# A change to a kernel

A Trainium2 kernel in raw Bass. Each change is traced through the code before it is run; then its result is given, and at the end why.

## The inputs

The reference program's inputs, by name, type and shape:

~~~text
x: float32 [4096, 512]
adj: float32 [4096, 4096]
L0_gnn_W: float32 [512, 512]
L0_gnn_b: float32 [512]
L0_gnn_src_proj: float32 [1, 8, 64]
L0_gnn_trg_proj: float32 [1, 8, 64]
L1_gnn_Wks: float32 [8, 512, 64]
L1_gnn_Wqs: float32 [8, 512, 64]
L1_gnn_Wvs: float32 [8, 512, 64]
L1_gnn_Wo: float32 [8, 64, 512]
~~~

## The kernel

This version passes the check below. Parts that the changes do not touch are left out, as marked.

~~~python
import math
from contextlib import ExitStack
import concourse.bass as bass
from concourse import mybir
F32 = mybir.dt.float32
F16 = mybir.dt.float16
BF16 = mybir.dt.bfloat16
ALU = mybir.AluOpType
ACT = mybir.ActivationFunctionType
AX = mybir.AxisListType
P = 128
N = 4096
F = 512
H = 8
D = 64
HP = H // 2
NT = N // P
KC = F // P
QB = 512
NB = N // QB
SUB = QB // P
EPS = 1e-5
G_RING = 8
P_RING = 8
DEN = 32
QUAD = P // DEN
QK_SCALE = 256.0
W_SCALE = 256.0
H_SCALE = 16.0
# ... lines 30 to 35 stand in the diff
def layer0_project(nc, T, DR):
    with ExitStack() as ctx:
        def sb(name, shape, dt=F32):
            return ctx.enter_context(nc.sbuf_tensor(name, shape, dt))
        def pb(name, shape, dt=F32):
            return ctx.enter_context(nc.psum_tensor(name, shape, dt))
        def sem(name):
            return ctx.enter_context(nc.semaphore("a_" + name))
        rows = [sb(f"a_rows{s}", [P, N]) for s in range(SUB)]
        xg = sb("a_xg", [P, SUB, F])
        h = sb("a_h", [P, SUB, F])
        hT = sb("a_hT", [P, 2, KC, QB], F16)
        wT = sb("a_wT", [P, KC, F])
        wS = sb("a_wS", [P, 2, KC, F], F16)
        wn = sb("a_wn", [P, KC, F])
        pj = sb("a_pj", [P, KC, 2 * H])
        wpj = sb("a_wpj", [P, KC, 2 * H])
        wpjS = sb("a_wpjS", [P, 2, KC, 2 * H], F16)
        bcol = sb("a_bcol", [P, KC])
        bias = sb("a_bias", [P, F])
        bp = sb("a_bp", [2 * H, 1])
        stats = sb("a_stats", [P, SUB, 6])
        mv = sb("a_mv", [P, SUB, 2])
        std = sb("a_std", [P, SUB])
        rstd = sb("a_rstd", [P, SUB])
        nmr = sb("a_nmr", [P, SUB])
        eps = sb("a_eps", [P, 1])
# ... lines 63 to 68 stand in the diff
        small = pb("a_small", [P, 3, P])
        tq = small[:, 0, 0:SUB * 2 * H].rearrange("p (s k) -> p s k", s=SUB)
        setup, amp = small[:, 1, 0:KC * 2 * H], small[0:NT, 2, :]
        s_passed = sem("waits_passed")
        s_w = sem("w_in")
        s_row = [sem(f"row_in{s}") for s in range(SUB)]
        s_x = [sem(f"x_in{s}") for s in range(SUB)]
        s_rank = sem("row_ranked")
# ... lines 77 to 83 stand in the diff
        s_std = sem("std")
        s_norm = sem("norm")
        s_h = sem("h")
# ... lines 87 to 92 left out
        s_tq = sem("t_columns")
        s_wv = sem("wv")
        s_r = sem("r")
# ... lines 96 to 101 stand in the diff
        block = ctx.enter_context(nc.Block())
        @block.sync
        def _(sp):
            sp.dma_start(T["identf"][:, :], DR["identf"]).then_inc(s_w, 16)
            sp.dma_start(T["identb"][:, :], DR["identb"]).then_inc(s_w, 16)
# ... lines 107 to 110 left out
            sp.dma_start(bias[:, :], DR["b"].partition_broadcast(P)).then_inc(s_w, 16)
            sp.sem_inc(s_rank, SUB)
            with sp.Fori(0, NB) as g:
                for s in range(SUB):
                    sp.wait_ge(s_rank, g * SUB + (s + 1))
                    sp.dma_start(rows[s][:, :], DR["adj"][bass.ds(g * QB + s * P, P), :]).then_inc(s_row[s], 16)
            sp.wait_ge(s_am, 1)
            sp.dma_start(DR["amax"].rearrange("(t p) -> t p", p=P), am_row[:, :]).then_inc(s_amout, 16)
            sp.wait_ge(s_amout, 16)
        def load_x(pool, g):
            for s in range(SUB):
                wait_apart(pool, s_h, g * SUB + (s + 1), s_passed)
                pool.dma_start(xg[:, s, :], DR["x"][bass.ds(g * QB + s * P, P), :]).then_inc(s_x[s], 16)
        def in_blocks(eng, body):
            with eng.Fori(0, NB - 1) as g:
                body(g, False)
            body(NB - 1, True)
        @block.gpsimd
        def _(pool):
# ... lines 130 to 138 stand in the diff
            dve.wait_ge(s_set, 1)
            nc.vector.tensor_copy(wpj[:, :, :], setup.rearrange("p (c k) -> p c k", c=KC)).then_inc(s_setc, 1)
            dve.wait_ge(s_set, 2)
            nc.vector.tensor_copy(bp[:, :], setup[0:2 * H, 0:1]).then_inc(s_setc, 1)
            dve.wait_ge(s_wh, 1)
            nc.vector.scalar_tensor_tensor(out=wS[:, 1, :, :], in0=wT[:, :, :], scalar=W_SCALE, in1=wS[:, 0, :, :],
                                           op0=ALU.mult, op1=ALU.subtract).then_inc(s_ws, 1)
            dve.wait_ge(s_wh, 2)
            nc.vector.scalar_tensor_tensor(out=wpjS[:, 1, :, :], in0=wpj[:, :, :], scalar=W_SCALE, in1=wpjS[:, 0, :, :],
                                           op0=ALU.mult, op1=ALU.subtract).then_inc(s_ws, 1)
            def bn(g, s):
                dve.wait_ge(s_x[s], g * 16 + 16)
                nc.vector.bn_stats(stats[:, s, :], xg[:, s, :]).then_inc(s_chain, 1)
            def aggregate(g):
                wait_apart(dve, s_chain, g * (SUB + 1) + SUB, s_passed)
                for s in range(SUB):
                    nc.vector.bn_aggr(mv[:, s, :], stats[:, s, :]).then_inc(s_mv, 1)
            def norm(g):
                dve.wait_ge(s_std, g + 1)
                nc.vector.reciprocal(rstd[:, :], std[:, :]).then_inc(s_chain, 1)
                dve.wait_ge(s_chain, g * (SUB + 1) + (SUB + 1))
                nc.vector.scalar_tensor_tensor(out=nmr[:, :], in0=mv[:, :, 0], scalar=-1.0, in1=rstd[:, :],
                                               op0=ALU.mult, op1=ALU.mult).then_inc(s_norm, 1)
            def rank(g, s):
                dve.wait_ge(s_row[s], g * 16 + 16)
# ... lines 164 to 172 stand in the diff
            norm(0)
            def body(g, last):
                for c in range(KC):
                    dve.wait_ge(s_hTh, g * KC + (c + 1))
                    nc.vector.scalar_tensor_tensor(out=hT[:, 1, c, :], in0=tp[c % 2][:, :], scalar=H_SCALE, in1=hT[:, 0, c, :],
                                                   op0=ALU.mult, op1=ALU.subtract).then_inc(s_hT, 1)
                rank(g, 0)
                if not last:
                    for s in range(SUB):
                        bn(g + 1, s)
# ... lines 183 to 194 stand in the diff
                rank(g, 3)
            in_blocks(dve, body)
            dve.wait_ge(s_amp, 1)
            nc.vector.tensor_copy(am_row[:, :], amp).then_inc(s_am, 1)
        @block.scalar
        def _(act):
            act.wait_ge(s_w, 16 * 7)
            nc.scalar.activation(wS[:, 0, :, :], wT[:, :, :], ACT.Copy, scale=W_SCALE).then_inc(s_wh, 1)
            act.wait_ge(s_setc, 2)
# ... lines 204 to 209 stand in the diff
            def relu(g):
                act.wait_ge(s_norm, g + 1)
                for s in range(SUB):
                    nc.scalar.activation(h[:, s, :], xg[:, s, :], ACT.Relu, bias=nmr[:, s:s + 1],
                                         scale=rstd[:, s:s + 1]).then_inc(s_h, 1)
            root(0)
            relu(0)
            def body(g, last):
                for c in range(KC):
                    act.wait_ge(s_tp, g * KC + (c + 1))
                    nc.scalar.activation(hT[:, 0, c, :], tp[c % 2][:, :], ACT.Copy, scale=H_SCALE).then_inc(s_hTh, 1)
                act.wait_ge(s_stp, g + 1)
                nc.scalar.activation(st[:, :], stp[:, :], ACT.Identity, bias=bp[:, :],
                                     scale=1.0 / (W_SCALE * H_SCALE)).then_inc(s_st, 1)
                act.wait_ge(s_rout, g * 16 + 16)
                act.wait_ge(s_st, g + 1)
# ... lines 226 to 235 stand in the diff
            in_blocks(act, body)
            act.wait_ge(s_rout, 16 * NB + 16)
        @block.tensor
        def _(pe):
            pe.wait_ge(s_w, 16 * 7)
            for c in range(KC):
                for k in range(KC):
                    mm = nc.tensor.matmul(setup[:, c * 2 * H:(c + 1) * 2 * H], wn[:, k, c * P:(c + 1) * P], pj[:, k, :],
                                          start=(k == 0), stop=(k == KC - 1), skip_group_check=True)
            mm.then_inc(s_set, 1)
            pe.wait_ge(s_setc, 1)
            for k in range(KC):
                mm = nc.tensor.matmul(setup[0:2 * H, 0:1], pj[:, k, :], bcol[:, k:k + 1],
                                      start=(k == 0), stop=(k == KC - 1))
            mm.then_inc(s_set, 1)
            pe.sem_inc(s_hT, 2)
            pe.sem_inc(s_v, SUB)
            pe.wait_ge(s_ws, 2)
            def body(g, last):
                for c in range(KC):
# ... lines 256 to 258 left out
                    for s in range(SUB):
                        mm = nc.tensor.transpose(tp[c % 2][:, s * P:(s + 1) * P], h[:, s, c * P:(c + 1) * P],
                                                 T["identf"][:, :])
                    mm.then_inc(s_tp, 1)
                pe.wait_ge(s_hT, g * KC + KC + 2)
                for c in range(KC):
                    for i, j in TERMS:
                        mm = nc.tensor.matmul(stp[:, :], wpjS[:, i, c, :], hT[:, j, c, :],
                                              start=(c == 0 and i == j == 0), stop=(c == KC - 1 and i == 1))
                mm.then_inc(s_stp, 1)
                for s in range(SUB):
                    pe.wait_ge(s_v, g * SUB + (s + 1))
                    for c in range(KC):
                        for i, j in TERMS:
                            mm = nc.tensor.matmul(vp[s][:, :], hT[:, i, c, s * P:(s + 1) * P], wS[:, j, c, :],
                                                  start=(c == 0 and i == j == 0), stop=(c == KC - 1 and i == 1))
                    mm.then_inc(s_vp, 1)
                    if s == 1:
                        wait_apart(pe, s_st, g + 1, s_passed)
                        for u in range(SUB):
                            mm = nc.tensor.transpose(tq[:, u, :], st[:, u * P:(u + 1) * P], T["identf"][0:2 * H, 0:2 * H])
                        mm.then_inc(s_tq, 1)
            in_blocks(pe, body)
# ... lines 282 to 309 stand in the diff
        def pb(name, shape, dt=F32):
# ... lines 311 to 557 stand in the diff
    PAIRS = 2 * HP
    with ExitStack() as ctx:
        def sb(name, shape, dt=F32):
            return ctx.enter_context(nc.sbuf_tensor(name, shape, dt))
        def pb(name, shape, dt=F32):
            return ctx.enter_context(nc.psum_tensor(name, shape, dt))
        def sem(name):
            return ctx.enter_context(nc.semaphore("c_" + name))
        xg = sb("c_xg", [P, SUB, F])
        h = sb("c_h", [P, SUB, F])
        hT = sb("c_hT", [P, 2, KC, QB], F16)
        W = [sb(f"c_w{x}", [P, KC, F]) for x in "qkv"]
        WS = [sb(f"c_w{x}S", [P, 2, KC, F], F16) for x in "qkv"]
# ... lines 571 to 581 left out
        vp = [pb(f"c_vp{i}", [P, F]) for i in range(2)]
        s_passed = sem("waits_passed")
        s_w = sem("w_in")
        s_x = [sem(f"x_in{s}") for s in range(SUB)]
        s_chain = sem("vector_chain")
# ... lines 587 to 602 left out
        s_v = sem("v_split")
# ... lines 604 to 625 left out
        def in_blocks(eng, body):
            with eng.Fori(0, NB - 1) as g:
                body(g, False)
            body(NB - 1, True)
# ... lines 630 to 660 left out
            def body(g, last):
                for c in range(KC):
                    dve.wait_ge(s_hTh, g * KC + (c + 1))
                    nc.vector.scalar_tensor_tensor(out=hT[:, 1, c, :], in0=tp[c][:, :], scalar=H_SCALE, in1=hT[:, 0, c, :],
                                                   op0=ALU.mult, op1=ALU.subtract).then_inc(s_hT, 1)
                for j in range(PAIRS):
                    dve.wait_ge(s_hi, g * PAIRS + (j + 1))
                    nc.vector.scalar_tensor_tensor(out=lo[:, j % RING, :], in0=qp[j % 2][:, :], scalar=UNSCALE,
                                                   in1=hi[:, j % RING, :], op0=ALU.mult, op1=ALU.subtract).then_inc(s_lo, 1)
                    if not last and j < SUB:
                        bn(g + 1, j)
                    if not last and j == SUB:
                        aggregate(g + 1)
                    if not last and j == SUB + 1:
                        norm(g + 1)
                for s in range(SUB):
                    dve.wait_ge(s_vh, g * SUB + (s + 1))
                    nc.vector.scalar_tensor_tensor(out=vt[:, s, :, 1, :], in0=vp[s % 2][:, :].rearrange("p (h k) -> p h k", h=HP),
                                                   scalar=UNSCALE, in1=vt[:, s, :, 0, :], op0=ALU.mult,
                                                   op1=ALU.subtract).then_inc(s_v, 1)
# ... lines 681 to 698 left out
            def body(g, last):
                for c in range(KC):
                    act.wait_ge(s_tp, g * KC + (c + 1))
                    nc.scalar.activation(hT[:, 0, c, :], tp[c][:, :], ACT.Copy, scale=H_SCALE).then_inc(s_hTh, 1)
                for j in range(PAIRS):
                    act.wait_ge(s_qout[j % RING], g * (32 * PAIRS // RING) + 32 * (j // RING + 1))
                    act.wait_ge(s_qp, g * PAIRS + (j + 1))
                    nc.scalar.activation(hi[:, j % RING, :], qp[j % 2][:, :], ACT.Copy, scale=UNSCALE).then_inc(s_hi, 1)
                    if not last and j == SUB:
                        root(g + 1)
                act.wait_ge(s_vout, g * (16 * SUB) + 16 * SUB)
                for s in range(SUB):
                    act.wait_ge(s_vp, g * SUB + (s + 1))
                    nc.scalar.activation(vt[:, s, :, 0, :], vp[s % 2][:, :].rearrange("p (h k) -> p h k", h=HP), ACT.Copy,
                                         scale=UNSCALE).then_inc(s_vh, 1)
                    if not last:
                        relu(g + 1, s)
# ... lines 716 to 748 left out
def layer1_attention(nc, T, DR):
    TILES = 2 * HP * NT
    PAIR = 2 * NT
    STEPS = HP * NT
    LAG = 2
    F_RING, H_RING = 4, 8
    H_STEPS = H_RING // 2
    GROUPS = 4
    PER = NT // GROUPS
    MC = N // QB
    GUARDS = 2 * SUB * MC
    CW = 1024
# ... lines 761 to 764 left out
    MASK_OPS = 1 + SUB * ROW_OPS
    FIRST_G, LAST_G = 5, 29
    MT_STEP = 10
    COPY_STEP, SPREAD_STEP, WO_STEP, STORE_STEP = LAG, 3, 11, 28
# ... lines 769 to 787 left out
    AHEAD = NT - MT_STEP
# ... lines 789 to 817 left out
    def by_pool(t):
        return t % F_RING in POOL_SLOTS
    def split_count(t):
        return sum(by_pool(k) == by_pool(t) for k in range(t + 1))
    with ExitStack() as ctx:
        def sb(name, shape, dt=F32):
            return ctx.enter_context(nc.sbuf_tensor(name, shape, dt))
        def pb(name, shape, dt=F32):
            return ctx.enter_context(nc.psum_tensor(name, shape, dt))
        def sem(name):
            return ctx.enter_context(nc.semaphore("d_" + name))
        KA = sb("d_KA", [P, 2, 2, N], F16)
        KB = sb("d_KB", [P, 2, N], F16)
        V = sb("d_V", [P, NT, 2, P], F16)
        QA = sb("d_QA", [P, 2, 2, QB], F16)
        QL = sb("d_QL", [P, 2, 2, QB], F16)
        MR = sb("d_MR", [P, SUB, N], BF16)
        MT = sb("d_MT", [P, NT, QB], BF16)
        stage = sb("d_stage", [P, 2, CW])
# ... lines 837 to 839 left out
        PH = sb("d_PH", [P, H_RING, QB], F16)
        PL = sb("d_PL", [P, H_RING, QB], F16)
# ... lines 842 to 845 left out
        dT = sb("d_dT", [P, QB])
# ... lines 847 to 857 left out
        acc = pb("d_acc", [P, QB])
        den = pb("d_den", [P, QB])
# ... lines 860 to 862 left out
        s_passed = sem("waits_passed")
# ... lines 864 to 869 left out
        s_stage = [sem(f"adj_in{i}") for i in range(2)]
# ... lines 871 to 875 left out
        s_P = sem("exp_done")
        s_low = sem("low_by_vector")
        s_lowp = sem("low_by_gpsimd")
        s_used = sem("steps_used")
        s_G = sem("guard_scores")
# ... lines 881 to 888 left out
        s_rb = sem("reciprocal")
        s_oN = sem("normalised")
        s_x = sem("x1_in")
# ... lines 892 to 938 left out
            def store(nb):
                wait_apart(sp, s_m1, nb * M1_USES + (M1_USES + 1), s_passed)
                sp.dma_start(DR["out"][bass.ds(nb * QB, QB), :].rearrange("(s p) f -> p s f", p=P), xr[:, :, :]).then_inc(s_out, 16)
                wait_apart(sp, s_out, nb * 16 + 16, s_passed)
# ... lines 943 to 1007 left out
            def copy_acc(nb, hp):
                act.wait_ge(s_used, nb * STEPS + ((hp + 1) * NT + H_STEPS))
                nc.scalar.activation(oN[:, hp, :], acc[:, :], ACT.Copy).then_inc(s_ac, 1)
# ... lines 1011 to 1056 left out
                nc.vector.tensor_scalar(brow[:, :], T["amax"][:, bass.ds(nb * SUB, SUB)], 1.0, -1.0,
                                        ALU.max, ALU.add).then_inc(s_mk, 1)
# ... lines 1059 to 1072 left out
                nc.vector.tensor_tensor(dblk[:, s, :], dblk[:, s, :], T["identf"][:, :], ALU.max).then_inc(s_mk, 1)
# ... lines 1074 to 1101 left out
            def reciprocal(nb, hp, k):
                dve.wait_ge(s_m1w, nb * M1_USES + (hp + 2))
                ins = nc.vector.reciprocal(rb[:, k * P:(k + 1) * P], misc1[:, k * P:(k + 1) * P])
                ins.then_inc(s_m1 if k == SUB - 1 else s_rb, 1)
# ... lines 1106 to 1114 left out
            def finish(nb, hp, mb):
                if mb == COPY_STEP:
                    copy_den(nb, hp)
                if recip_step(hp) <= mb < recip_step(hp) + SUB:
                    reciprocal(nb, hp, mb - recip_step(hp))
                if mb == recip_step(hp) + SUB:
                    normalise(nb, hp)
                s = (mb - WO_STEP - 2) // 3
                if hp == HP - 1 and (mb - WO_STEP - 2) % 3 == 0 and 0 <= s < SUB:
                    add_rows(nb, s)
# ... lines 1125 to 1168 left out
        def _(pe):
# ... lines 1170 to 1203 left out
            def products(nb, step):
# ... lines 1205 to 1222 left out
                for i in range(QUAD):
                    x, half = divmod(i, 2)
                    mm = nc.tensor.matmul(den[i * DEN:(i + 1) * DEN, :], scale1[:, :], (PH, PL)[half][:, (2 * step + x) % H_RING, :],
# ... lines 1226 to 1231 left out
            def project_out(nb, s):
# ... lines 1233 to 1235 left out
                for c in range(HP):
                    mm = nc.tensor.matmul(misc1[:, :], oN[:, c, s * P:(s + 1) * P], wo[:, c, :],
                                          start=(c == 0), stop=(c == HP - 1))
                mm.then_inc(s_m1w, 1)
            def finish(nb, hp, mb):
                if mb == SPREAD_STEP:
                    spread_den(nb, hp)
                s = (mb - WO_STEP) // 3
                if hp == HP - 1 and (mb - WO_STEP) % 3 == 0 and 0 <= s < SUB:
                    project_out(nb, s)
# ... lines 1246 to 1254 left out
            def body(nb, first):
                for hp in range(HP):
                    uses = nb * M0_USES + M0_START
                    for mb in range(NT):
                        step = hp * NT + mb
# ... lines 1260 to 1268 left out
                        if hp == 0 and mb >= AHEAD - 1:
                            at = 0 if mb < AHEAD else m0_index["mask", 0, mb - AHEAD] + 1
                            pe.wait_ge(s_m0, uses + at)
                        if mb % PER == 0:
                            pe.wait_ge(s_KB[mb // PER], nb * (32 * HP) + 32 * (hp + 1))
                        guards = list(guards_of(mb))
                        it, par, count = nb * HP + (hp + 1), (hp + 1) % 2, nb * 2 + (hp + 1) // 2
# ... lines 1276 to 1299 left out
            with pe.Fori(0, NB - 1) as i:
                body(i + 1, False)
            for step in range(STEPS - LAG, STEPS):
                products(NB - 1, step)
            for mb in range(NT):
                finish(NB - 1, HP - 1, mb)
def build(nc, DR):
    with ExitStack() as ctx:
        def sb(name, shape, dt=F32):
            return ctx.enter_context(nc.sbuf_tensor(name, shape, dt))
        T = {
            "identf": sb("identf", [P, P]), "identb": sb("identb", [P, P], BF16),
            "amax": sb("amax", [P, NT]),
        }
# ... lines 1314 to 1321 stand in the diff
        layer1_attention(nc, T, DR)
_SCRATCH = [("amax", (N,), F32), ("r", (H, N), F32), ("x1", (N, F), F32), ("v1", (HP, N, 2 * P), F16),
            ("qh", (F, N), F16), ("ql", (F, N), F16), ("kh", (F, N), F16), ("kl", (F, N), F16)]
def kernel(**inputs):
# ... lines 1326 to 1329 left out
    proj = np.zeros((F, 2 * H), np.float32)
    for hd in range(H):
        proj[hd * D:(hd + 1) * D, hd] = a["L0_gnn_src_proj"][0, hd]
        proj[hd * D:(hd + 1) * D, H + hd] = a["L0_gnn_trg_proj"][0, hd]
    arrays = {
        "x": a["x"], "adj": a["adj"], "adjT": a["adj"].T, "W0": a["L0_gnn_W"], "W0T": a["L0_gnn_W"].T,
# ... lines 1336 to 1345 left out
    DR = {k[3:]: nc.dram_tensor(k, v.shape, mybir.dt.from_np(v.dtype), kind="ExternalInput").ap() for k, v in arrays.items()}
# ... lines 1347 to 1350 left out
~~~

## The check

Each version is built for the chip and then run in the instruction-level simulator with its race detector on. The run must end, and the outputs must be finite and agree with the reference within bounds. A version can fail by a data race, a semaphore race, a deadlock, NaN or inf, wrong values, a read of memory that it has not written, or a refusal by the build. The simulator fills memory that was never written with NaN and refuses most reads of bytes that still belong to an earlier tile. The race detector takes semaphore waits and drains, with what follows from them, as order. Queue order serves between TensorE's matmuls and transposes, except in the row-tile case below; on another engine it does not order a compute instruction's write after an earlier compute instruction's read, whatever the distance. It also counts as data races, when nothing orders them, two engines on one PSUM bank and 32-partition quadrant, reads included; two matmuls from different row tiles of one tiling mode into one bank and quadrant; and two Pool instructions in which different Q7 cores both read or both write the same 16 partitions, the cores being counted from each operand's start partition. A wait on an engine's compute instruction covers its earlier compute instructions. Most reads of SBUF or PSUM bytes last written under another tensor's name are refused, padding included.

## Change 1, to the kernel above

~~~diff
--- before.py
+++ after.py
@@ -30,6 +30,7 @@
 TERMS = ((0, 0), (0, 1), (1, 0))
 C_ROW = 4096.0
 CREDIT = 2 * HP * NT
+T_FLOOR = -70.0
 def wait_apart(eng, sem, value, passed):
     eng.wait_ge(sem, value)
     eng.sem_inc(passed, 1)
@@ -63,6 +64,8 @@
         st = sb("a_st", [2 * H, QB])
         r_sb = sb("a_r", [H, QB])
         am_row = sb("a_am_row", [NT, P])
+        tc = sb("a_tc", [P, SUB, H])
+        tz = sb("a_tz", [P, SUB, H])
         tp = [pb(f"a_tp{i}", [P, QB]) for i in range(2)]
         vp = [pb(f"a_vp{i}", [P, F]) for i in range(SUB)]
         stp = pb("a_stp", [2 * H, QB])
@@ -77,7 +80,7 @@
         s_wh = sem("weights_high")
         s_ws = sem("weights_split")
         s_hTh = sem("hT_high")
-        s_nv = sem("nv_done")
+        s_tc = sem("t_clamped")
         s_chain = sem("vector_chain")
         s_eps = sem("eps")
         s_mv = sem("variance")
@@ -96,6 +99,7 @@
         s_rout = sem("r_stored")
         s_vp = sem("v_psum")
         s_v = sem("v_done")
+        s_vw = sem("v_weighted")
         s_amp = sem("amax_transposed")
         s_am = sem("amax_row")
         s_amout = sem("amax_stored")
@@ -130,9 +134,17 @@
             pool.memset(eps[:, :], EPS).then_inc(s_eps, 1)
             pool.sem_inc(s_h, SUB)
             load_x(pool, 0)
+            def weigh_v(g, s):
+                pool.wait_ge(s_v, g * SUB + (s + 1 + SUB))
+                rows = T["V"][:, bass.ds(g * SUB + s, 1), :, :].rearrange("p a h k -> p (a h) k")
+                nc.gpsimd.tensor_tensor(rows[:, :, 0:D], rows[:, :, 0:D], rows[:, :, D:D + 1].to_broadcast([P, H, D]),
+                                        ALU.mult).then_inc(s_vw, 1)
             def body(g, last):
                 if not last:
                     load_x(pool, g + 1)
+                pool.wait_ge(s_wv, g * 2 + 4)
+                for s in range(SUB):
+                    weigh_v(g, s)
             in_blocks(pool, body)
         @block.vector
         def _(dve):
@@ -164,9 +176,18 @@
                 nc.vector.reduce_max(T["amax"][:, bass.ds(g * SUB + s, 1)], rows[s][:, :], AX.X).then_inc(s_rank, 1)
             def store_v(g, s):
                 dve.wait_ge(s_vp, g * SUB + (s + 1))
-                nc.vector.scalar_tensor_tensor(out=T["V"][:, bass.ds(g * SUB + s, 1), :].rearrange("p a n -> p (a n)"),
-                                               in0=vp[s][:, :], scalar=1.0 / (W_SCALE * H_SCALE), in1=bias[:, :],
+                rows = T["V"][:, bass.ds(g * SUB + s, 1), :, :].rearrange("p a h k -> p (a h) k")
+                nc.vector.scalar_tensor_tensor(out=rows[:, :, 0:D], in0=vp[s][:, :].rearrange("p (h k) -> p h k", h=H),
+                                               scalar=1.0 / (W_SCALE * H_SCALE),
+                                               in1=bias[:, :].rearrange("p (h k) -> p h k", h=H),
                                                op0=ALU.mult, op1=ALU.add).then_inc(s_v, 1)
+            def clamp_t(g):
+                dve.wait_ge(s_tq, g + 1)
+                dve.wait_ge(s_wv, g * 2 + 2)
+                nc.vector.tensor_scalar(tc[:, :, :], tq[:, :, H:2 * H], T_FLOOR, None, ALU.max).then_inc(s_tc, 1)
+                dve.wait_ge(s_tc, g * 2 + 1)
+                nc.vector.scalar_tensor_tensor(out=tz[:, :, :], in0=tq[:, :, H:2 * H], scalar=1.0 / 99.0, in1=tc[:, :, :],
+                                               op0=ALU.mult, op1=ALU.add).then_inc(s_tc, 1)
             for s in range(SUB):
                 bn(0, s)
             aggregate(0)
@@ -183,12 +204,10 @@
                     aggregate(g + 1)
                 store_v(g, 0)
                 store_v(g, 1)
+                clamp_t(g)
                 rank(g, 1)
                 if not last:
                     norm(g + 1)
-                dve.wait_ge(s_wv, g * 2 + 2)
-                nc.vector.tensor_scalar(T["nv"][:, bass.ds(g * SUB, SUB), :], T["v"][:, bass.ds(g * SUB, SUB), :],
-                                        -1.0, None, ALU.mult).then_inc(s_nv, 1)
                 store_v(g, 2)
                 store_v(g, 3)
                 rank(g, 2)
@@ -204,6 +223,7 @@
             nc.scalar.activation(wpjS[:, 0, :, :], wpj[:, :, :], ACT.Copy, scale=W_SCALE).then_inc(s_wh, 1)
             act.wait_ge(s_eps, 1)
             act.sem_inc(s_rout, 16)
+            act.sem_inc(s_wv, 2)
             def root(g):
                 act.wait_ge(s_mv, g * SUB + SUB)
                 nc.scalar.activation(std[:, :], mv[:, :, 1], ACT.Sqrt, bias=eps[:, :]).then_inc(s_std, 1)
@@ -226,10 +246,9 @@
                 nc.scalar.activation(r_sb[:, :], st[0:H, :], ACT.Exp, scale=0.99).then_inc(s_r, 1)
                 act.wait_ge(s_r, g + 1)
                 act.dma_start(DR["r"][:, bass.ds(g * QB, QB)], r_sb[:, :]).then_inc(s_rout, 16)
-                act.wait_ge(s_tq, g + 1)
-                nc.scalar.activation(T["w"][:, bass.ds(g * SUB, SUB), :], tq[:, :, H:2 * H], ACT.Exp).then_inc(s_wv, 1)
-                nc.scalar.activation(T["v"][:, bass.ds(g * SUB, SUB), :], tq[:, :, H:2 * H], ACT.Exp,
-                                     scale=0.01).then_inc(s_wv, 1)
+                act.wait_ge(s_tc, g * 2 + 2)
+                nc.scalar.activation(T["u"][:, bass.ds(g * SUB, SUB), :], tc[:, :, :], ACT.Exp, scale=-0.99).then_inc(s_wv, 1)
+                nc.scalar.activation(T["V"][:, bass.ds(g * SUB, SUB), :, D], tz[:, :, :], ACT.Exp, scale=0.99).then_inc(s_wv, 1)
                 if not last:
                     root(g + 1)
                     relu(g + 1)
@@ -282,28 +301,18 @@
             pe.wait_ge(s_rank, SUB + NT)
             nc.tensor.transpose(amp, T["amax"][:, :], T["identf"][:, :]).then_inc(s_amp, 1)
 def layer0_attention(nc, T, DR):
-    TILES = 2 * HP * NT
-    TILES_P = TILES // QUAD
-    TILES_V = TILES - TILES_P
-    QUADS = TILES // QUAD
-    GROUPS = 4
-    PER = NT // GROUPS
-    AHEAD = PER
-    PREP_STEP = NT - 4 - AHEAD
-    EXP_LAG = 2
-    COPY_STEP, FIN_STEP, STORE_STEP = 4, 10, 12
-    def by_pool(t):
-        return t % QUAD == QUAD - 1
-    def nth(t):
-        return t // QUAD + 1 if by_pool(t) else (QUAD - 1) * (t // QUAD) + t % QUAD + 1
-    def prepared_at(hp, mb):
-        if hp == HP - 1 and 0 <= mb - PREP_STEP < AHEAD:
-            return 1, mb - PREP_STEP
-        if hp == 0 and mb + AHEAD < NT:
-            return 0, mb + AHEAD
-        return None
-    def exp_at(hp, mb):
-        return prepared_at(hp, mb - EXP_LAG) if mb >= EXP_LAG else None
+    K = D + 1
+    PAIR = 2
+    LOADS = NT // PAIR
+    STAGES = 4
+    A_RING = 3
+    P_STEPS = 2
+    PER_BANK = QB // K
+    GROUPS = H * SUB
+    BANKS = -(-GROUPS // PER_BANK)
+    COPY_STEP, FIN_STEP, STORE_LOAD = 2, 4, 8
+    def bank_of(h, s):
+        return divmod(h * SUB + s, PER_BANK)
     with ExitStack() as ctx:
         def sb(name, shape, dt=F32):
             return ctx.enter_context(nc.sbuf_tensor(name, shape, dt))
@@ -311,247 +320,154 @@
             return ctx.enter_context(nc.psum_tensor(name, shape, dt))
         def sem(name):
             return ctx.enter_context(nc.semaphore("b_" + name))
-        A = sb("b_A", [P, NT, QB])
-        R = sb("b_R", [P, H, QB])
-        am = sb("b_am", [P, QB])
-        G = sb("b_G", [P, G_RING, QB])
-        PT = sb("b_P", [P, P_RING, QB])
-        ones = sb("b_ones", [P, DEN])
+        R = sb("b_R", [P, 2, H, QB])
+        am = sb("b_am", [P, 2, QB])
+        stage = sb("b_stage", [P, STAGES, PAIR, QB])
+        PT = sb("b_P", [P, P_STEPS, H, QB])
+        oS = sb("b_oS", [P, GROUPS, K])
+        rden = sb("b_rden", [P, GROUPS, 1])
+        o = sb("b_o", [P, 2, SUB, D])
         xg = sb("b_xg", [P, SUB, F])
-        oT = sb("b_oT", [P, QB])
-        dT = sb("b_dT", [P, QB])
-        dsum = sb("b_dsum", [P, SUB, 2])
-        rden = sb("b_rden", [P, SUB, 2])
-        o = sb("b_o", [P, SUB, P])
-        acc = [pb(f"b_acc{i}", [P, QB]) for i in range(2)]
-        den = [pb(f"b_den{i}", [P, QB]) for i in range(2)]
-        fin_o = pb("b_fin_o", [P, SUB, P])
-        fin_d = pb("b_fin_d", [P, SUB, P])
+        acc = [pb(f"b_acc{i}", [P, QB]) for i in range(BANKS)]
+        A = [pb(f"b_A{i}", [P, QB]) for i in range(A_RING)]
         s_passed = sem("waits_passed")
-        s_ones = sem("ones")
-        s_am = sem("amax_in")
-        s_R = [sem(f"r_in{i}") for i in range(HP)]
-        s_A = [sem(f"adj_in{i}") for i in range(GROUPS)]
-        s_sub = sem("adj_shifted_by_vector")
-        s_subp = sem("adj_shifted_by_gpsimd")
+        s_am = [sem(f"amax_in{i}") for i in range(2)]
+        s_R = [sem(f"r_in{i}") for i in range(2)]
+        s_stage = [sem(f"adj_in{i}") for i in range(STAGES)]
+        s_sub = sem("adj_shifted")
         s_exp = sem("adj_exp")
-        s_G = sem("g_ready")
-        s_U = sem("u_ready")
-        s_P = sem("p_by_vector")
-        s_Pp = sem("p_by_gpsimd")
+        s_P = sem("p_ready")
         s_used = sem("p_used")
         s_copy = sem("acc_copied")
-        s_fin = sem("fin_ready")
-        s_chain = sem("vector_chain")
-        s_done = sem("x1_part_done")
+        s_rd = sem("den_inverted")
+        s_o = sem("o_scaled")
+        s_fin = sem("x1_part_done")
         s_x = sem("x_in")
         s_out = sem("x1_stored")
         block = ctx.enter_context(nc.Block())
-        def in_blocks(eng, body):
-            body(0, True, False)
-            with eng.Fori(0, NB - 2) as i:
-                body(i + 1, False, False)
-            body(NB - 1, False, True)
+        def each_block(eng, body):
+            body(0, 0, 0, True, False)
+            with eng.Fori(0, NB // 2 - 1) as i:
+                body(i * 2 + 1, i, 1, False, False)
+                body(i * 2 + 2, i + 1, 0, False, False)
+            body(NB - 1, NB // 2 - 1, 1, False, True)
         @block.sync
         def _(sp):
-            def load_am(nb):
-                sp.dma_start(am[:, :], DR["amax"][bass.ds(nb * QB, QB)].partition_broadcast(P)).then_inc(s_am, 16)
-            def load_r(nb, hp):
-                for x in range(2):
-                    src = DR["r"][2 * hp + x, bass.ds(nb * QB, QB)]
-                    sp.dma_start(R[:, 2 * hp + x, :], src.partition_broadcast(P)).then_inc(s_R[hp], 16)
-            def load_a(nb, i):
-                src = DR["adjT"][i * PER * P:(i + 1) * PER * P, bass.ds(nb * QB, QB)]
-                sp.dma_start(A[:, i * PER:(i + 1) * PER, :], src.rearrange("(m p) n -> p m n", p=P)).then_inc(s_A[i], 16)
+            def load_r(nb, par):
+                sp.dma_start(am[:, par, :], DR["amax"][bass.ds(nb * QB, QB)].partition_broadcast(P)).then_inc(s_am[par], 16)
+                for h in range(H):
+                    sp.dma_start(R[:, par, h, :], DR["r"][h, bass.ds(nb * QB, QB)].partition_broadcast(P)).then_inc(s_R[par], 16)
+            def load_a(nb, k):
+                src = DR["adjT"][k * PAIR * P:(k + 1) * PAIR * P, bass.ds(nb * QB, QB)]
+                sp.dma_start(stage[:, k % STAGES, :, :], src.rearrange("(m p) n -> p m n", p=P)).then_inc(s_stage[k % STAGES], 16)
             def store(nb):
-                wait_apart(sp, s_done, nb * HP + (HP + 1), s_passed)
+                wait_apart(sp, s_fin, nb * H + H, s_passed)
                 sp.dma_start(DR["x1"][bass.ds(nb * QB, QB), :].rearrange("(s p) f -> p s f", p=P), xg[:, :, :]).then_inc(s_out, 16)
                 wait_apart(sp, s_out, nb * 16 + 16, s_passed)
-            load_am(0)
-            load_a(0, 0)
             load_r(0, 0)
-            for i in range(1, GROUPS):
-                load_a(0, i)
-            for hp in range(1, HP):
-                load_r(0, hp)
-            def body(nb, first, last):
-                for hp in range(HP):
-                    for mb in range(NT):
-                        step = hp * NT + mb
-                        if hp == 0 and mb == STORE_STEP:
-                            if not first:
-                                store(nb - 1)
-                            sp.dma_start(xg[:, :, :], DR["x"][bass.ds(nb * QB, QB), :].rearrange("(s p) f -> p s f", p=P)).then_inc(s_x, 16)
-                        if last:
-                            continue
-                        if hp == 0 and mb == NT - 1:
-                            wait_apart(sp, s_sub, nb * (NT // 2) + NT // 2, s_passed)
-                            wait_apart(sp, s_subp, nb * (NT // 2) + NT // 2, s_passed)
-                            load_am(nb + 1)
-                        if mb == NT - 1:
-                            t = 2 * step + 1
-                            wait_apart(sp, s_G, nb * TILES_V + nth(t - 1), s_passed)
-                            wait_apart(sp, s_U, nb * TILES_P + nth(t), s_passed)
-                            load_r(nb + 1, hp)
-                        if hp == HP - 1 and mb % PER == PER - 1:
-                            t = 2 * step + 1
-                            wait_apart(sp, s_P, nb * TILES_V + (TILES_V + nth(t - 1)), s_passed)
-                            wait_apart(sp, s_Pp, nb * TILES_P + (TILES_P + nth(t)), s_passed)
-                            load_a(nb + 1, mb // PER)
-            in_blocks(sp, body)
+            def body(nb, half, par, first, last):
+                for k in range(LOADS):
+                    if not (first and k < STAGES):
+                        wait_apart(sp, s_exp, nb * NT + (PAIR * (k - STAGES) + PAIR), s_passed)
+                    load_a(nb, k)
+                    if k == STAGES and not last:
+                        if not first:
+                            wait_apart(sp, s_sub, nb * NT, s_passed)
+                            wait_apart(sp, s_P, nb * (NT * H), s_passed)
+                        load_r(nb + 1, 1 - par)
+                    if k == STORE_LOAD:
+                        if not first:
+                            store(nb - 1)
+                        sp.dma_start(xg[:, :, :], DR["x"][bass.ds(nb * QB, QB), :].rearrange("(s p) f -> p s f", p=P)).then_inc(s_x, 16)
+            each_block(sp, body)
             store(NB - 1)
-        def shift_adj(eng, engine, nb, m):
-            if m < 2:
-                engine.wait_ge(s_am, nb * 16 + 16)
-            engine.wait_ge(s_A[m // PER], nb * 16 + 16)
-            eng.tensor_tensor(A[:, m, :], A[:, m, :], am[:, :], ALU.subtract).then_inc(s_sub if m % 2 else s_subp, 1)
         @block.gpsimd
         def _(pool):
-            pool.memset(ones[:, :], 1.0).then_inc(s_ones, 1)
-            pool.sem_inc(s_Pp, TILES_P)
-            for m in range(0, AHEAD, 2):
-                shift_adj(nc.gpsimd, pool, 0, m)
-            def body(nb, first, last):
-                for hp in range(HP):
-                    for mb in range(NT):
-                        prep = prepared_at(hp, mb)
-                        if prep and prep[1] % 2 == 0 and not (last and prep[0]):
-                            shift_adj(nc.gpsimd, pool, nb + prep[0], prep[1])
-                        t = 2 * (hp * NT + mb) + 1
-                        if not by_pool(t):
-                            continue
-                        if hp == 0:
-                            pool.wait_ge(s_exp, nb * NT + (mb + 1))
-                        pool.wait_ge(s_used, nb * QUADS + (t // QUAD + 1))
-                        pool.wait_ge(s_U, nb * TILES_P + nth(t))
-                        nc.gpsimd.tensor_tensor(PT[:, t % P_RING, :], G[:, t % G_RING, :], A[:, mb, :], ALU.mult).then_inc(s_Pp, 1)
-            in_blocks(pool, body)
+            def shift_adj(nb, half, par, m):
+                if m == 0:
+                    pool.wait_ge(s_am[par], half * 16 + 16)
+                if m % PAIR == 0:
+                    k = m // PAIR
+                    pool.wait_ge(s_stage[k % STAGES], nb * (16 * LOADS // STAGES) + 16 * (k // STAGES + 1))
+                tile = stage[:, m // PAIR % STAGES, m % PAIR, :]
+                nc.gpsimd.tensor_tensor(tile, tile, am[:, par, :], ALU.subtract).then_inc(s_sub, 1)
+            def add_o(nb, h):
+                if h == 0:
+                    pool.wait_ge(s_rd, nb + 1)
+                    pool.wait_ge(s_x, nb * 16 + 16)
+                view = oS[:, h * SUB:(h + 1) * SUB, 0:D]
+                by = rden[:, h * SUB:(h + 1) * SUB, :].to_broadcast([P, SUB, D])
+                nc.gpsimd.tensor_tensor(o[:, h % 2, :, :], view, by, ALU.mult).then_inc(s_o, 1)
+                pool.wait_ge(s_o, nb * H + (h + 1))
+                cols = slice(h * D, (h + 1) * D)
+                nc.gpsimd.tensor_tensor(xg[:, :, cols], xg[:, :, cols], o[:, h % 2, :, :], ALU.add).then_inc(s_fin, 1)
+            def body(nb, half, par, first, last):
+                for m in range(NT):
+                    shift_adj(nb, half, par, m)
+                    if not first and FIN_STEP <= m < FIN_STEP + H:
+                        add_o(nb - 1, m - FIN_STEP)
+            each_block(pool, body)
+            for h in range(H):
+                add_o(NB - 1, h)
         @block.scalar
         def _(act):
-            def exp_adj(nb, m):
-                act.wait_ge(s_sub if m % 2 else s_subp, nb * (NT // 2) + (m // 2 + 1))
-                nc.scalar.activation(A[:, m, :], A[:, m, :], ACT.Exp).then_inc(s_exp, 1)
-            for m in range(AHEAD):
-                exp_adj(0, m)
-            def body(nb, first, last):
-                for hp in range(HP):
-                    act.wait_ge(s_R[hp], nb * 32 + 32)
-                    for mb in range(NT):
-                        for x in range(2):
-                            t = 2 * (hp * NT + mb) + x
-                            if by_pool(t):
-                                continue
-                            act.wait_ge(s_P, nb * TILES_V + (TILES_V + nth(t) - G_RING // QUAD * (QUAD - 1)))
-                            head = 2 * hp + x
-                            nc.scalar.activation(G[:, t % G_RING, :], R[:, head, :], ACT.Relu,
-                                                 bias=T["nv"][:, mb, head:head + 1],
-                                                 scale=T["w"][:, mb, head:head + 1]).then_inc(s_G, 1)
-                        prep = exp_at(hp, mb)
-                        if prep and not (last and prep[0]):
-                            exp_adj(nb + prep[0], prep[1])
-            in_blocks(act, body)
+            def exp_adj(nb, m, first):
+                act.wait_ge(s_sub, nb * NT + (m + 1))
+                if not (first and m < A_RING):
+                    act.wait_ge(s_P, nb * (NT * H) + (m - A_RING + 1) * H)
+                nc.scalar.activation(A[m % A_RING][:, :], stage[:, m // PAIR % STAGES, m % PAIR, :], ACT.Exp).then_inc(s_exp, 1)
+            def copy_acc(nb, b, again):
+                if b == 0:
+                    act.wait_ge(s_used, nb * NT + NT)
+                    if again:
+                        act.wait_ge(s_fin, nb * H)
+                groups = slice(b * PER_BANK, min((b + 1) * PER_BANK, GROUPS))
+                size = (groups.stop - groups.start) * K
+                nc.scalar.activation(oS[:, groups, :].rearrange("p g k -> p (g k)"), acc[b][:, 0:size], ACT.Copy).then_inc(s_copy, 1)
+            def body(nb, half, par, first, last):
+                for m in range(NT):
+                    exp_adj(nb, m, first)
+                    if m == COPY_STEP and not first:
+                        for b in range(BANKS):
+                            copy_acc(nb - 1, b, True)
+            each_block(act, body)
+            for b in range(BANKS):
+                copy_acc(NB - 1, b, True)
         @block.vector
         def _(dve):
-            dve.sem_inc(s_P, TILES_V)
-            def copy_acc(nb, hp):
-                dve.wait_ge(s_used, nb * QUADS + (P_RING // QUAD + (hp + 1) * 2 * NT // QUAD))
-                nc.vector.tensor_copy(oT[:, :], acc[hp % 2][:, :]).then_inc(s_copy, 1)
-                nc.vector.tensor_copy(dT[:, :], den[hp % 2][:, :]).then_inc(s_copy, 1)
-            def divide(nb, hp):
-                dve.wait_ge(s_fin, nb * HP + (hp + 1))
-                view = fin_d[:, :, :].rearrange("p s (e j c) -> p s j e c", e=2, j=2)[:, :, :, :, 0]
-                nc.vector.tensor_reduce(dsum[:, :, :], view, AX.X, ALU.add).then_inc(s_chain, 1)
-                at = nb * (HP * 3) + hp * 3
-                dve.wait_ge(s_chain, at + 1)
-                nc.vector.reciprocal(rden[:, :, :], dsum[:, :, :]).then_inc(s_chain, 1)
-                dve.wait_ge(s_chain, at + 2)
-                nc.vector.tensor_tensor(o[:, :, :].rearrange("p s (j d) -> p s j d", j=2),
-                                        fin_o[:, :, :].rearrange("p s (j d) -> p s j d", j=2),
-                                        rden[:, :, :].unsqueeze(3).to_broadcast([P, SUB, 2, D]), ALU.mult).then_inc(s_chain, 1)
-                dve.wait_ge(s_chain, at + 3)
-                if hp == 0:
-                    dve.wait_ge(s_x, nb * 16 + 16)
-                cols = slice(hp * P, (hp + 1) * P)
-                nc.vector.tensor_tensor(xg[:, :, cols], xg[:, :, cols], o[:, :, :], ALU.add).then_inc(s_done, 1)
-            def finish(nb, hp, mb):
-                if mb == COPY_STEP:
-                    copy_acc(nb, hp)
-                if mb == FIN_STEP:
-                    divide(nb, hp)
-            for m in range(1, AHEAD, 2):
-                shift_adj(nc.vector, dve, 0, m)
-            def body(nb, first, last):
-                for hp in range(HP):
-                    for mb in range(NT):
-                        q, head = 2 * (hp * NT + mb) // QUAD, 2 * hp + 1
-                        prep = prepared_at(hp, mb)
-                        if prep and prep[1] % 2 and not (last and prep[0]):
-                            shift_adj(nc.vector, dve, nb + prep[0], prep[1])
-                        if mb % 2 == 0:
-                            t = QUAD * q + QUAD - 1
-                            if mb == 0:
-                                dve.wait_ge(s_R[hp], nb * 32 + 32)
-                            dve.wait_ge(s_Pp, nb * TILES_P + (TILES_P + nth(t) - G_RING // QUAD))
-                            nc.vector.tensor_scalar(G[:, t % G_RING, :], R[:, head, :], T["w"][:, mb + 1, head:head + 1],
-                                                    T["v"][:, mb + 1, head:head + 1], ALU.mult, ALU.max).then_inc(s_U, 1)
-                            dve.wait_ge(s_used, nb * QUADS + (q + 1))
-                        if hp == 0:
-                            dve.wait_ge(s_exp, nb * NT + (mb + 1))
-                        for x in range(2):
-                            t = 2 * (hp * NT + mb) + x
-                            if by_pool(t):
-                                continue
-                            dve.wait_ge(s_G, nb * TILES_V + nth(t))
-                            nc.vector.scalar_tensor_tensor(out=PT[:, t % P_RING, :], in0=G[:, t % G_RING, :],
-                                                           scalar=T["v"][:, mb, 2 * hp + x:2 * hp + x + 1], in1=A[:, mb, :],
-                                                           op0=ALU.add, op1=ALU.mult).then_inc(s_P, 1)
-                        if hp:
-                            finish(nb, hp - 1, mb)
-                        elif not first:
-                            finish(nb - 1, HP - 1, mb)
-            in_blocks(dve, body)
-            for mb in range(NT):
-                finish(NB - 1, HP - 1, mb)
+            def invert(nb):
+                dve.wait_ge(s_copy, nb * BANKS + BANKS)
+                nc.vector.reciprocal(rden[:, :, :], oS[:, :, D:K]).then_inc(s_rd, 1)
+            def body(nb, half, par, first, last):
+                for m in range(NT):
+                    if m == 0:
+                        dve.wait_ge(s_R[par], half * (16 * H) + 16 * H)
+                    dve.wait_ge(s_exp, nb * NT + (m + 1))
+                    if not (first and m < P_STEPS):
+                        dve.wait_ge(s_used, nb * NT + (m - P_STEPS + 1))
+                    for h in range(H):
+                        nc.vector.scalar_tensor_tensor(out=PT[:, m % P_STEPS, h, :], in0=R[:, par, h, :],
+                                                       scalar=T["u"][:, m, h:h + 1], in1=A[m % A_RING][:, :],
+                                                       op0=ALU.max, op1=ALU.mult).then_inc(s_P, 1)
+                    if m == COPY_STEP + 1 and not first:
+                        invert(nb - 1)
+            each_block(dve, body)
+            invert(NB - 1)
         @block.tensor
         def _(pe):
-            pe.wait_ge(s_ones, 1)
-            pe.sem_inc(s_used, P_RING // QUAD)
-            pe.sem_inc(s_copy, 4)
-            pe.sem_inc(s_done, 1)
-            def transposes(nb, hp):
-                pe.wait_ge(s_copy, nb * (2 * HP) + (2 * hp + 6))
-                pe.wait_ge(s_done, nb * HP + (hp + 1))
-                for s in range(SUB):
-                    nc.tensor.transpose(fin_o[:, s, :], oT[:, s * P:(s + 1) * P], T["identf"][:, :])
-                for s in range(SUB):
-                    mm = nc.tensor.transpose(fin_d[:, s, :], dT[:, s * P:(s + 1) * P], T["identf"][:, :])
-                mm.then_inc(s_fin, 1)
-            def body(nb, first, last):
-                for hp in range(HP):
-                    pe.wait_ge(s_copy, nb * (2 * HP) + (2 * hp + 2))
-                    for j in range(2 * NT // QUAD):
-                        t0 = 2 * hp * NT + QUAD * j
-                        for i in range(QUAD):
-                            t = t0 + i
-                            mb, x = (t // 2) % NT, t % 2
-                            head = 2 * hp + x
-                            if by_pool(t):
-                                pe.wait_ge(s_Pp, nb * TILES_P + (TILES_P + nth(t)))
-                            else:
-                                pe.wait_ge(s_P, nb * TILES_V + (TILES_V + nth(t)))
-                            nc.tensor.matmul(acc[hp % 2][x * D:(x + 1) * D, :], T["V"][:, mb, head * D:(head + 1) * D],
-                                             PT[:, t % P_RING, :], start=(mb == 0), stop=(mb == NT - 1))
-                        for i in range(QUAD):
-                            t = t0 + i
-                            mm = nc.tensor.matmul(den[hp % 2][i * DEN:(i + 1) * DEN, :], ones[:, :], PT[:, t % P_RING, :],
-                                                  start=(j == 0), stop=(j == 2 * NT // QUAD - 1), tile_position=(0, i * DEN))
-                        mm.then_inc(s_used, 1)
-                        if j == 3 and hp:
-                            transposes(nb, hp - 1)
-                        elif j == 3 and not first:
-                            transposes(nb - 1, HP - 1)
-            in_blocks(pe, body)
-            transposes(NB - 1, HP - 1)
+            def body(nb, half, par, first, last):
+                for m in range(NT):
+                    for h in range(H):
+                        if m == 0 and not first:
+                            pe.wait_ge(s_copy, nb * BANKS + (bank_of(h, SUB - 1)[0] + 1 - BANKS))
+                        pe.wait_ge(s_P, nb * (NT * H) + (m * H + h + 1))
+                        for s in range(SUB):
+                            b, g = bank_of(h, s)
+                            mm = nc.tensor.matmul(acc[b][:, g * K:(g + 1) * K], PT[:, m % P_STEPS, h, s * P:(s + 1) * P],
+                                                  T["V"][:, m, h, :], start=(m == 0 and g == 0), stop=(m == NT - 1),
+                                                  skip_group_check=True)
+                    mm.then_inc(s_used, 1)
+            each_block(pe, body)
 def layer1_project(nc, T, DR):
     RING = 4
     UNSCALE = QK_SCALE / (W_SCALE * H_SCALE)
@@ -1314,8 +1230,8 @@
         with ExitStack() as layer0:
             def sb0(name, shape, dt=F32):
                 return layer0.enter_context(nc.sbuf_tensor(name, shape, dt))
-            T["V"] = sb0("V0", [P, NT, F])
-            T["w"], T["v"], T["nv"] = (sb0(x, [P, NT, H]) for x in ("w", "v", "nv"))
+            T["V"] = sb0("V0", [P, NT, H, D + 1])
+            T["u"] = sb0("u0", [P, NT, H])
             layer0_project(nc, T, DR)
             layer0_attention(nc, T, DR)
         layer1_project(nc, T, DR)
~~~

### Trace

1. The diff, in order.
 - `T_FLOOR = -70.0` is new. In `layer0_project`, `tc` and `tz` [P, SUB, H] are new, `s_nv` becomes `s_tc`, and `s_vw` is added.
 - Pool gains `weigh_v`, in place on `T["V"]`, behind `s_wv` and `s_v`.
 - `store_v` writes columns 0:D of 65-wide rows. `clamp_t` reads `tq` and writes `tc`, `tz`. The `nv` product is gone.
 - ACT adds `sem_inc(s_wv, 2)`. It writes `T["u"]` and column D of `T["V"]` from `tc` and `tz`, and no longer reads `tq`.
 - `layer0_attention` is rewritten: K=65, five `acc` banks, a ring of three PSUM tiles `A`, four `stage` slots, two `PT` steps, double `R` and `am`, and new semaphores.
 - `T["V"]` becomes [P, NT, H, 65]; `T["u"]` replaces `w`, `v`, `nv`.

2. The arithmetic. The old product was max(r·e^t, e^{0.01t})·A. The new one is max(r, u)·A with u = e^{-0.99·max(t,-70)}, and V is scaled by e^{0.99·tz} with tz = t/99 + max(t,-70). The weight is therefore e^{0.01t+0.99max(t,-70)}, which is e^t above the floor, and the product is unchanged. The largest u is e^{69.3}, about 1e30, finite in fp32. Column 64 sums the weights, giving the denominator.

3. Is `tq` protected now that DVE reads it? PE rewrites it in block g+1 after `wait_apart(pe, s_st, g + 2, ...)` in value terms. ACT's `s_st` increment of block g+1 follows `act.wait_ge(s_tc, g * 2 + 2)` of block g, so both DVE reads are complete. The `amp` transpose shares the bank, but waits for `s_rank` at SUB+NT, after every `clamp_t`.

4. `tc` and `tz` for g=0: DVE waits `s_wv` 2, met by `act.sem_inc(s_wv, 2)`. It then raises `s_tc` to 1, waits, and raises it to 2. ACT waits 2 and raises `s_wv` to 4. For g=1, DVE waits 4, so both reads of block 0 are over before the rewrite. Each DVE instruction here has at most one PSUM tensor input.

5. `weigh_v`, g=0: Pool waits `s_wv` 4 (column D of block 0) and `s_v` 5..8. PE's `sem_inc(s_v, SUB)` gives 4, and the four `store_v` give 5..8. For g=7 it waits `s_wv` 18 and `s_v` 33..36, all reached. Does Pool hold up a load that DVE needs? `load_x(pool, g + 1)` comes earlier in the body, so `bn`, `aggregate`, `root` and `norm` can proceed to `store_v(g, 3)`. Nothing circular is left. `s_vw` is never waited on; the hand-over of `T["V"]` to attention rests on the end of the Block.

6. Space in attention. PSUM: PER_BANK = 512//65 = 7, GROUPS 32, BANKS 5, plus 3 for `A`, is exactly 8 banks. SBUF: `R` and `PT` take 32 KiB each, `stage` 16 KiB, and `V0` 65 KiB, well below 208 KiB in all with the rest.

7. The accumulation flags: `start=(m == 0 and g == 0)`. PE reaches g=0 first in each bank, and all 128 output rows span four quadrants. The Trainium skill's PSUM page says that one `first_mm` clears the bits of the bank over the quadrants written, and that later groups on disjoint columns then overwrite where the bit is clear. Groups g=1..6 at m=0 overwrite, and m≥1 adds. The flags hold.

8. `stage`: load k waits `s_exp` at nb·32+2(k-4)+2. For k=4 that is 2, so m=0,1 of slot 0 have been read by ACT. For k=0 in block 1 it is 26, so m=24,25 (k=12, slot 0) have been read. 16 loads is a multiple of 4, so the slot order continues across blocks.

9. `PT`: P_STEPS is 2 and 32 is a multiple of 2. DVE at m waits `s_used` nb·32+m-1, so step m-2 has been consumed, also across a block edge.

10. The ring `A`: ACT writes `A[m % A_RING]`, with m local to the block, while DVE reads it as `in1=A[m % A_RING]`. ACT's guard is `s_P >= nb*(NT*H) + (m - A_RING + 1)*H`. Within block 0, m=3 waits 8: DVE's step 0, the last reader of slot 0, is over. m=31 waits 232, so step 28 is over, slot 1 in both cases. Inside a block the guard fits.
 Does it fit across the edge? 32 is not a multiple of 3. At the end of block 0, m=29 uses slot 2, m=30 slot 0, m=31 slot 1. In block 1, m=0 uses slot 0 and waits `s_P` 256-16 = 240, meaning steps 0..29 are over. The last reader of slot 0 is step 30, whose eight increments run from 241 to 248. At m=1 (slot 1) the wait is 248, but its last reader is step 31, up to 256. At m=2 (slot 2) the wait is 256, enough.

11. Does another wait order ACT's write of m=0 after DVE's step 30? `act.wait_ge(s_sub, 33)` follows Pool's shift, which waits on `s_am[1]` and `s_stage[0]`. The stage load's guard is `s_exp` 26, ACT's own progress. The `am` load for block 1 was issued in block 0 at k=4 with `first`, without an `s_P` wait. The `s_used` wait in `copy_acc` comes only at m == COPY_STEP = 2, after both writes. ACT's earlier waits reach only `s_P` 232. No path orders the write after the reads of step 30, so two engines meet unordered on one PSUM bank, one reading and one writing. The skill's PSUM page calls such an overlap a collision. The overwritten tile could also corrupt step 30's product.

12. Remaining places. `copy_acc(nb-1)` waits `s_used` nb·32, and PE's m=0 waits `s_copy` bank by bank: for nb=1, h=0 needs 1, h=7 (bank 4) needs 5. ACT reaches the copies after m=2, needing `s_P` 256 from the old block only, so no cycle forms. `o[:, h % 2]` at h+2 is rewritten after the wait on `s_o` for h+1, which covers the add of h. `rden` and `oS` are guarded by `s_fin` in `copy_acc`. `R` and `am` are reloaded behind `s_P` nb·256 and `s_sub` nb·32. `store(nb-1)` at k=8 waits on adds at m=4..11, whose stage loads (k up to 5) were already issued.

13. Weighing. The projection edits and the other rings close. The `A` ring fails at the first block edge, m=0 and m=1 of block 1, where the guard assumes the slot order continues but it restarts. The missing order is there on every schedule, so a detector that follows waits should flag it. Wrong values would be the later sign of the same fault. The forecast is a data race on the PSUM tile `A[0]`.

Verdict before the run: it fails with a data race (chance of passing: 4 in 100).

### Result

The version failed with a data race.

~~~text
RaceCondition: Single-core race (core 0)
WRITE(b_A0) without proper synchronization with prior op WRITE(b_A0) which is Activation instruction #145, but this WRITE is only synchronized with Activation instructions through #144.
Prior Instruction I-1855 : ACT Activation wait:S[b_p_ready]>=224 out=[dt.float32@b_A0_set:[[512, 128], [1, 512]]] in=[dt.float32@b_stage_set+3072:[[4096, 128], [1, 512]], 0, 1, 0] func=ActivationFunctionType.Exp  update:S[b_adj_exp]++1
Current Instruction I-1878 : ACT Activation wait:S[b_p_ready]>=R[Activation_tmp_1875] out=[dt.float32@b_A0_set:[[512, 128], [1, 512]]] in=[dt.float32@b_stage_set:[[4096, 128], [1, 512]], 0, 1, 0] func=ActivationFunctionType.Exp  update:S[b_adj_exp]++1
~~~

## Trying a fix

Step 10 found this. The prior write I-1855, with its wait at 224 = (30 - 2) * 8, is m=30 of block 0; I-1878 is m=0 of block 1. A two-slot ring divides NT and makes the unchanged guard name the slot's last reader.

~~~diff
--- before.py
+++ after.py
@@ -306,5 +306,5 @@
     LOADS = NT // PAIR
     STAGES = 4
-    A_RING = 3
+    A_RING = 2
     P_STEPS = 2
     PER_BANK = QB // K
~~~

At block 1, m=0 now waits s_P 248, which covers step 30, and m=1 waits 256, which covers step 31. PSUM falls to seven banks. The new risk is a cycle at m=2, which waits 264 before copy_acc; DVE's step 0 needs only s_used 31 from the old block, so the copies are still reached. The PT and stage rings divide their counts. A later hidden fault, in the adds or the layer hand-over, remains possible. Chance of passing: 88 in 100.

The patched version passed the check.

The run confirms that two slots with the unchanged guard remove the race for the check, with no cycle at m=2; the patched version was not run on a chip. The patch cures the fault. It gives up the third PSUM tile, so ACT can lead DVE by less in each block. The guard in `exp_adj` could be mended instead, with waits of 248 and 256 at block 1's first two steps.

## Why change 1 failed

The checker does not take ACT's queue as order between two of its writes to the same bytes: the later one needs a wait that covers the earlier, or an explicit drain between them. In this ring that order comes through DVE, whose `s_P` increments follow its wait on `s_exp`. A guard that stops before the slot's last reading step therefore leaves both the write pair and DVE's reads unordered. Those reads are on another engine, so ACT's queue orders nothing against them.

Before the change `A` had a tile in SBUF for every `mb`, so no two values of `mb` shared one. Its reload for the next block waited on `s_P` and `s_Pp`.

On a chip. This kernel was not run on a chip.

The trace in hindsight. The forecast was right, and step 10 decided it. Steps 10 and 11 name ACT's write against DVE's reads, and step 13 only the tile; the message reports ACT's write against ACT's own earlier write. Both follow from the one short wait.

Step 2, "the product is unchanged", is true for t ≥ −70; below that the product differs where r exceeds e^{69.3}. Step 7, "Groups g=1..6", holds for banks 0 to 3; bank 4 has 32 − 28 = 4 groups, so g=1..3.

Step 10's second place, m=1 with 248 where 256 is needed, is the same fault, and the patched version removes it too. In step 12, ACT's wait at m=2 of block 1 becomes 264 in the patched version, so it then needs DVE's step 0 of the new block, and still no cycle forms. The pass of the patched version supports the other closed steps in the simulator.

To carry over, for the check. When a ring is indexed by a counter that restarts each block, check the guard of the first slots against the last holder in the previous block whenever the ring length does not divide the trip count.
